# A change to a kernel

A Trainium2 kernel in raw Bass. Each change is traced through the code before it is run; then its result is given, and at the end why.

## The inputs

The reference program's inputs, by name, type and shape:

~~~text
x: float32 [128, 64, 128]
ctx_1024: float32 [128, 64, 128]
L0_xattn_Wk_w: float32 [128, 128]
L0_xattn_Wk_b: float32 [128]
L0_xattn_Wq_w: float32 [128, 128]
L0_xattn_Wq_b: float32 [128]
L0_xattn_Wv_w: float32 [128, 128]
L0_xattn_Wv_b: float32 [128]
L0_xattn_Wo_w: float32 [128, 128]
L0_xattn_Wo_b: float32 [128]
L0_ffn_qweights: int32 [6, 128, 128]
L0_ffn_scales: float32 [6, 128, 8]
L0_ffn_biases: float32 [6, 128]
L0_ffn_lora_a: float32 [6, 32, 128]
L0_ffn_lora_b: float32 [6, 128, 32]
L0_ffn_ln_gamma: float32 [3, 128]
L0_ffn_ln_beta: float32 [3, 128]
~~~

## The kernel

This version passes the check below. Parts that the changes do not touch are left out, as marked.

~~~python
from contextlib import ExitStack
import concourse.bass as bass
from concourse import mybir
F32 = mybir.dt.float32
F16 = mybir.dt.float16
BF16 = mybir.dt.bfloat16
I32 = mybir.dt.int32
ALU = mybir.AluOpType
ACT = mybir.ActivationFunctionType
AX_X = mybir.AxisListType.X
BATCH, SEQ, D = 128, 64, 128
HEADS = 16
DH = D // HEADS
TOKENS = BATCH * SEQ
P = 128
TILE = P
CHUNK = 512
TPC = CHUNK // TILE
NCHUNK = TOKENS // CHUNK
PPC = CHUNK // (2 * SEQ)
GROUPS = 4
SLOTS = HEADS // GROUPS
TERMS = 4
GROUP = 16
NSC = D // GROUP
RANK = 32
NLIN = 6
NBLK = 3
EPS = 1e-5
SCALE = 1.0 / (DH ** 0.5)
STACK_DMAS = TERMS * SLOTS + TERMS
ROW_BQ, ROW_BK, ROW_BV, ROW_BO = 0, 1, 2, 3
ROW_BL = 4
ROW_GAMMA = ROW_BL + NLIN
ROW_BETA = ROW_GAMMA + NBLK
NROWS = ROW_BETA + NBLK
BIAS_ROWS = [ROW_BV, ROW_BO, ROW_BL, ROW_BL + 2, ROW_BL + 4]
STAGES = 8
EARLY = {13: (0,), 14: (1, 2), 16: (3, 4)}
FIRST_STEP = 5
def build(nc, x, ctx_in, wk, bk, wq, bq, wv, bv, wo, bo, qw, qs, qb, la, lb, gamma, beta, out):
    x_t = x.rearrange("b s d -> (b s) d").rearrange("(c t p) d -> c p t d", t=TPC, p=P)
    ctx_t = ctx_in.rearrange("b s d -> (b s) d").rearrange("(c t p) d -> c p t d", t=TPC, p=P)
    out_t = out.rearrange("b s d -> (b s) d").rearrange("(c t p) d -> c p t d", t=TPC, p=P)
    x_pt = x.rearrange("b s d -> (b s) d").rearrange("(c t p) d -> p c t d", t=TPC, p=P)
    parts_dram = nc.dram_tensor("qk_parts", [NCHUNK, 2, 2, P, CHUNK], F16, kind="Internal").ap()
    with ExitStack() as es:
        def sb(name, shape, dt=F32):
            return es.enter_context(nc.sbuf_tensor(name, shape, dt))
        def ps(name, shape, dt=F32):
            return es.enter_context(nc.psum_tensor(name, shape, dt))
        def sem(name):
            return es.enter_context(nc.semaphore(name))
        ident = sb("ident", [P, P])
        ident_bf = sb("ident_bf", [P, P], BF16)
        neg_ident = sb("neg_ident", [P, P], F16)
        minus_half = sb("minus_half", [P, 2 * TPC])
        w_in = {k: sb("w_in_" + k, [P, P]) for k in "qkvo"}
        rows = sb("rows", [NROWS, P])
        rows_h = sb("rows_h", [NROWS, P])
# ... lines 61 to 64 left out
        w_t = {k: sb("w_t_" + k, [P, P]) for k in "qkv"}
        wo_split = sb("wo_split", [P, 2, 2, P])
        wo_t = sb("wo_t", [P, 2, 2, P])
        cols = sb("cols", [P, NROWS])
        cols_h = sb("cols_h", [P, NROWS])
        row_mid = sb("row_mid", [NROWS, P], BF16)
        row_r1 = sb("row_r1", [NROWS, P])
        row_r2 = sb("row_r2", [NROWS, P])
        bias3 = sb("bias3", [P, P], BF16)
        pick = sb("pick", [P, NROWS], BF16)
        pick_a = sb("pick_a", [P, NROWS])
        pick_row = sb("pick_row", [P, len(BIAS_ROWS), P], BF16)
# ... lines 77 to 80 left out
        x_all = sb("x_all", [P, NCHUNK, TPC, D])
        ctx_sb = [sb(f"ctx_sb{i}", [P, TPC, D]) for i in range(2)]
# ... lines 83 to 93 left out
        q_stack = [sb(f"q_stack{i}", [P, GROUPS, SLOTS, CHUNK], F16) for i in range(2)]
        v_diag = [sb(f"v_diag{i}", [P, PPC * HEADS * 32]) for i in range(2)]
# ... lines 96 to 113 left out
        work1 = ps("work1", [P, CHUNK])
        bank = [score_ps[0][:, 0:CHUNK], score_ps[0][:, CHUNK:], score_ps[1][:, 0:CHUNK], score_ps[1][:, CHUNK:],
                att_ps[:, :], wo_ps[:, :], work0[:, :], work1[:, :]]
        s_wload = sem("s_wload")
        s_fload = sem("s_fload")
        s_const = sem("s_const")
        s_cast = sem("s_cast")
        s_wperm = sem("s_wperm")
        s_split = sem("s_split")
        s_tr = sem("s_tr")
        s_wready = sem("s_wready")
        s_pick = sem("s_pick")
# ... lines 126 to 129 left out
        s_weff = sem("s_weff")
        s_lint_ps = sem("s_lint_ps")
        s_lint = sem("s_lint")
        s_xin = [sem(f"s_xin{i}") for i in range(3)]
        s_ctxin = [sem(f"s_ctxin{i}") for i in range(2)]
        s_aggr = sem("s_aggr")
        s_bn = sem("s_bn")
        s_stats = sem("s_stats")
        s_rstd = sem("s_rstd")
# ... lines 139 to 174 left out
        def live(c):
            return not isinstance(c, int) or 0 <= c < NCHUNK
        def some(count):
            return not isinstance(count, int) or count > 0
        def query0(pair, b):
            return 256 * (pair // 2) + SEQ * (pair % 2) + TILE * b
# ... lines 181 to 190 left out
        def steps(eng, body):
            for t in range(FIRST_STEP, 8):
                body(t, t % 2)
            with eng.Fori(4, 8) as i:
                body(2 * i, 0)
                body(2 * i + 1, 1)
            for t in range(16, NCHUNK + STAGES - 1):
                body(t, t % 2)
        def first_layer_bank(v, t):
            return bank[6] if isinstance(t, int) and t == 2 else bank[3 - v]
        def transpose_bank(v, t):
            return bank[3] if isinstance(t, int) and t < FIRST_STEP else (None, bank[5], bank[4], bank[3])[v]
        def second_layer_bank(v, t):
            return bank[6] if isinstance(t, int) and t < FIRST_STEP else (None, bank[4], bank[3], bank[6])[v]
        block = es.enter_context(nc.Block())
        @block.sync
        def _(sp):
            for k, src in (("q", wq), ("k", wk)):
                sp.dma_start(w_in[k][:, :], src).then_inc(s_wload, 16)
            for r, src in ((ROW_BQ, bq), (ROW_BK, bk), (ROW_BV, bv), (ROW_BO, bo)):
                sp.dma_start(rows[r:r + 1, :], src.rearrange("(a n) -> a n", a=1)).then_inc(s_wload, 16)
            sp.dma_start(rows[ROW_BL:ROW_BL + NLIN, :], qb).then_inc(s_wload, 16)
            sp.dma_start(rows[ROW_GAMMA:ROW_GAMMA + NBLK, :], gamma).then_inc(s_wload, 16)
            sp.dma_start(rows[ROW_BETA:ROW_BETA + NBLK, :], beta).then_inc(s_wload, 16)
            for k, src in (("v", wv), ("o", wo)):
                sp.dma_start(w_in[k][:, :], src).then_inc(s_wload, 16)
            def chunk(c, par, half):
                if isinstance(c, int) and c == -2:
                    sp.dma_start(x_all[:, 2:, :, :], x_pt[:, 2:, :, :]).then_inc(s_xin[2], 16)
                    sp.dma_start(qw_in[:, :, :], qw.rearrange("l o d -> o l d")).then_inc(s_fload, 16)
                    sp.dma_start(qs_in[:, :, :], qs.rearrange("l o s -> o l s")).then_inc(s_fload, 16)
                    la_rows = la.rearrange("l r d -> (l r) d")
                    sp.dma_start(la_in[0][:, :], la_rows[0:P, :]).then_inc(s_fload, 16)
                    sp.dma_start(la_in[1][:, :], la_rows[P:, :]).then_inc(s_fload, 16)
                    sp.dma_start(lb_in[:, :, :], lb.rearrange("l o r -> o l r")).then_inc(s_fload, 16)
                if live(c + 4):
                    if live(c + 2):
                        sp.wait_ge(s_ctx_ps, c + 3)
                    sp.dma_start(ctx_sb[par][:, :, :], ctx_t[c + 4]).then_inc(s_ctxin[par], 16)
                if live(c + 2):
                    sp.wait_ge(s_q_lo, c + 3)
                    sp.dma_start(parts_dram[c + 2, 0].rearrange("l f t -> f l t"),
                                 parts[par][:, 0, :, :]).then_inc(s_q_out, 16)
                    if live(c):
                        sp.wait_ge(s_scores, PPC * (c + 1))
                    sp.wait_ge(s_k_lo, c + 3)
                    sp.dma_start(parts_dram[c + 2, 1].rearrange("l f t -> f l t"),
                                 parts[par][:, 1, :, :]).then_inc(s_k_out, 16)
                    sp.wait_ge(s_q_out, 16 * (c + 3))
                    for t in range(TERMS):
                        src = parts_dram[c + 2, 0, t % 2].rearrange("(g s j) t -> s j g t", g=GROUPS, s=SLOTS)
                        for s in range(SLOTS):
                            r = 32 * t + DH * s
                            sp.dma_start(q_stack[par][r:r + DH, :, s, :], src[s]).then_inc(s_stack[par], 16)
                    sp.wait_ge(s_k_out, 16 * (c + 3))
                    for t in range(TERMS):
                        sp.dma_start(k_stack[par][32 * t:32 * t + 32, :, :],
                                     parts_dram[c + 2, 1, t // 2].rearrange("(g r) t -> r g t", g=GROUPS)
                                     ).then_inc(s_stack[par], 16)
            sp.dma_start(x_all[:, 0, :, :], x_t[0]).then_inc(s_xin[0], 16)
            sp.dma_start(ctx_sb[0][:, :, :], ctx_t[0]).then_inc(s_ctxin[0], 16)
            sp.dma_start(x_all[:, 1, :, :], x_t[1]).then_inc(s_xin[1], 16)
            def step(t, par):
                k = t - 7
                if live(k):
                    sp.wait_ge(p_out, k + 1)
                    sp.dma_start(out_t[k], x_all[:, k, :, :]).then_inc(s_store, 16)
            chunks(sp, chunk, step)
            steps(sp, step)
            sp.wait_ge(s_store, 16 * NCHUNK)
        @block.gpsimd
        def _(pool):
            nc.gpsimd.memset(ident[:, :], 0.0).then_inc(s_const, 1)
            pool.wait_ge(s_const, 1)
            nc.gpsimd.affine_select(out=ident[:, :], in_=ident[:, :], compare_op=ALU.not_equal, fill=1.0, base=0,
                                    pattern=[[-1, P]], channel_multiplier=1).then_inc(s_const, 1)
            nc.gpsimd.memset(minus_half[:, :], -0.5).then_inc(s_const, 1)
            nc.gpsimd.memset(bias3[:, :], 0.0).then_inc(s_const, 1)
            nc.gpsimd.memset(wo_split[:, :, :, :], 0.0).then_inc(s_const, 1)
            for i in range(2):
                nc.gpsimd.memset(q_stack[i][:, :, :, :].bitcast(F32), 0.0).then_inc(s_const, 1)
            for i in range(2):
                nc.gpsimd.memset(v_diag[i][:, :], 0.0).then_inc(s_const, 1)
            def chunk(c, par, half):
                for p in range(PPC):
                    n = PPC * c + p
                    mc = c - (p == 0)
                    if live(mc):
                        m = n - 1
                        pool.wait_ge(s_rz, m + 1)
                        e = probs[(p - 1) % 4]
                        nc.gpsimd.tensor_tensor(e[:, :, :], e[:, :, :],
                                                rz[(p - 1) % 4][:, :].unsqueeze(1).broadcast_to([P, HEADS, SEQ]),
                                                ALU.mult).then_inc(s_probs, 1)
                    if p == 1 and live(c + 3):
                        pool.wait_ge(s_stats, c + 4)
                        if some(c + 3):
                            pool.wait_ge(s_xln, c + 3)
                        nc.gpsimd.tensor_tensor(rstd[:, :], veps[:, :], minus_half[:, 0:TPC], ALU.pow).then_inc(s_rstd, 1)
                        pool.wait_ge(s_rstd, c + 4)
                        nc.gpsimd.tensor_tensor(nmr[:, :], negmean[:, :], rstd[:, :], ALU.mult).then_inc(s_nmr, 1)
            def norm_scales(b, lo, hi, count):
                pool.wait_ge(p_st[b], count)
                nc.gpsimd.tensor_tensor(rs2[b][:, lo:hi], ve2[b][:, lo:hi], minus_half[:, lo:hi],
                                        ALU.pow).then_inc(p_rs[b], 1)
                pool.wait_ge(p_rs[b], count)
                nc.gpsimd.tensor_tensor(nmr2[b][:, lo:hi], nm2[b][:, lo:hi], rs2[b][:, lo:hi],
                                        ALU.mult).then_inc(p_nmr[b], 1)
            def step(t, par):
                if live(t) or live(t - 6):
                    if live(t - 7):
                        pool.wait_ge(p_z[3], t - 6)
                    norm_scales(0, 0 if live(t) else TPC, 2 * TPC if live(t - 6) else TPC, t + 1)
                if live(t - 4) or live(t - 2):
                    if live(t - 5):
                        pool.wait_ge(p_z[2], t - 4)
                    if live(t - 3):
                        pool.wait_ge(p_z[1], t - 2)
                    norm_scales(1, 0 if live(t - 4) else TPC, 2 * TPC if live(t - 2) else TPC, t - 1)
                if live(t):
                    if some(t - 1):
                        pool.wait_ge(p_zt[0], t - 1)
                    nc.gpsimd.tensor_tensor(z[0][par][:, :, :], x_all[:, t, :, :],
                                            rs2[0][:, 0:TPC].unsqueeze(2).broadcast_to([P, TPC, D]),
                                            ALU.mult).then_inc(p_z0, 1)
                    pool.wait_ge(p_nmr[0], t + 1)
                    pool.wait_ge(p_z0, t + 1)
                    nc.gpsimd.tensor_tensor(z[0][par][:, :, :], z[0][par][:, :, :],
                                            nmr2[0][:, 0:TPC].unsqueeze(2).broadcast_to([P, TPC, D]),
                                            ALU.add).then_inc(p_z[0], 1)
            chunks(pool, chunk, step)
            steps(pool, step)
        @block.vector
        def _(dve):
            dve.wait_ge(s_const, 2)
            nc.vector.tensor_copy(ident_bf[:, :], ident[:, :]).then_inc(s_cast, 1)
            nc.vector.tensor_scalar(neg_ident[:, :], ident[:, :], -1.0, None, ALU.mult).then_inc(s_cast, 1)
            nc.vector.tensor_tensor(pick_a[:, :], ident[:, 0:NROWS], ident[:, 32:32 + NROWS], ALU.add).then_inc(s_pick, 1)
            dve.wait_ge(s_pick, 1)
            nc.vector.tensor_tensor(pick[:, :], pick_a[:, :], ident[:, 64:64 + NROWS], ALU.add).then_inc(s_pick, 1)
            dve.wait_ge(s_pick, 2)
            for i, r in enumerate(BIAS_ROWS):
                nc.vector.tensor_copy(pick_row[:, i, :], pick[:, r:r + 1].broadcast_to([P, P])).then_inc(s_pick, 1)
            dve.wait_ge(s_wload, 16 * 11)
            dve.wait_ge(s_const, 5)
            wo_cols = w_in["o"][:, :].rearrange("p (j o u) -> p o u j", o=2, u=8)
            for o in range(2):
                for b in range(2):
                    dst = wo_split[:, o, b, :].rearrange("p (u b j) -> p b u j", u=8, b=2)
                    nc.vector.tensor_copy(dst[:, b], wo_cols[:, o]).then_inc(s_wperm, 1)
            nc.vector.tensor_copy(rows_h[:, :].rearrange("p (h j) -> p h j", j=DH),
                                  rows[:, :].rearrange("p (j h) -> p h j", j=DH)).then_inc(s_wperm, 1)
            nc.vector.tensor_copy(bias3[0:NROWS, :], rows[:, :]).then_inc(s_split, 1)
            dve.wait_ge(s_split, 1)
            nc.vector.tensor_tensor(row_r1[:, :], rows[:, :], bias3[0:NROWS, :], ALU.subtract).then_inc(s_split, 1)
            dve.wait_ge(s_split, 2)
            nc.vector.tensor_copy(bias3[32:32 + NROWS, :], row_r1[:, :]).then_inc(s_split, 1)
            nc.vector.tensor_copy(row_mid[:, :], row_r1[:, :]).then_inc(s_split, 1)
            dve.wait_ge(s_split, 4)
            nc.vector.tensor_tensor(row_r2[:, :], row_r1[:, :], row_mid[:, :],
                                    ALU.subtract).then_inc(s_split, 1)
            dve.wait_ge(s_split, 5)
            nc.vector.tensor_copy(bias3[64:64 + NROWS, :], row_r2[:, :]).then_inc(s_split, 1)
            def feed_forward_weights():
                dve.wait_ge(s_fload, 16 * 5)
                nc.vector.tensor_scalar(w_deq[:, :, :], qw_in[:, :, :], 1.0 / 7.5, -1.0, ALU.mult,
                                        ALU.add).then_inc(s_deq, 1)
                dve.wait_ge(s_deq, 1)
                nc.vector.tensor_tensor(
                    w_deq[:, :, :].rearrange("p l (s e) -> p (l s) e", e=GROUP),
                    w_deq[:, :, :].rearrange("p l (s e) -> p (l s) e", e=GROUP),
                    qs_in[:, :, :].rearrange("p l s -> p (l s)").unsqueeze(2).broadcast_to([P, NLIN * NSC, GROUP]),
                    ALU.mult).then_inc(s_deq, 1)
                dve.wait_ge(s_lbt_ps, 2)
                nc.vector.tensor_copy(lb_t[0][:, :], bank[4][:, 0:P]).then_inc(s_lbt, 1)
                nc.vector.tensor_copy(lb_t[1][:, :], bank[5][0:2 * RANK, 0:P]).then_inc(s_lbt, 1)
                dve.wait_ge(s_deq, 2)
                for i in range(NLIN):
                    dve.wait_ge(s_lora, i + 1)
                    nc.vector.tensor_tensor(w_eff[:, i, :], bank[i % 4][:, 0:P] if i < 4 else bank[i][:, 0:P],
                                            w_deq[:, i, :], ALU.add).then_inc(s_weff, 1)
            def combine(k, bn_done, step_done, used, done, st, ag, ve, nm):
                dve.wait_ge(bn_done, k + 1)
                nc.vector.tensor_tensor(ag[:, 0, :], st[:, :, 1], st[:, :, 4], ALU.add)
                nc.vector.scalar_tensor_tensor(ag[:, 1, :], st[:, :, 2], EPS * D, st[:, :, 5], ALU.add, ALU.add)
                nc.vector.tensor_tensor(ag[:, 2, :], st[:, :, 1], st[:, :, 4], ALU.subtract).then_inc(step_done, 1)
                dve.wait_ge(step_done, 2 * k + 1)
                nc.vector.scalar_tensor_tensor(ag[:, 3, :], ag[:, 2, :], 0.25, ag[:, 2, :], ALU.mult,
# ... lines 379 to 383 left out
                nc.vector.scalar_tensor_tensor(ve[:, :], ag[:, 1, :], 1.0 / D, ag[:, 3, :], ALU.mult,
                                               ALU.add).then_inc(done, 1)
            def chunk(c, par, half):
                if isinstance(c, int) and c == -1:
                    feed_forward_weights()
                for p in range(PPC):
                    n = PPC * c + p
                    if live(c):
                        dve.wait_ge(s_scores, n + 1)
                        if some(n - 1):
                            dve.wait_ge(s_shifted, n - 1)
                        nc.vector.tensor_reduce(negmax[p % 2][:, :],
                                                score_ps[p % 2][:, :].rearrange("p (h k) -> p k h", k=SEQ),
                                                AX_X, ALU.max, negate=True).then_inc(s_negmax, 1)
                    if p == 1 and live(c + 3):
                        if isinstance(c, int) and c + 3 < 3:
                            dve.wait_ge(s_xin[c + 3], 16)
                        for t in range(TPC):
                            ins = nc.vector.bn_stats(stats[:, t, :], x_all[:, c + 3, t, :])
                        ins.then_inc(s_bn, 1)
                        combine(c + 3, s_bn, s_aggr, s_nmr, s_stats, stats, agg, veps, negmean)
                    mc = c - (p == 0)
                    if live(mc):
                        m = n - 1
                        q = (p - 1) % 2
                        dve.wait_ge(s_exp, m + 1)
                        nc.vector.tensor_reduce(zsum[q][:, :], probs[(p - 1) % 4][:, :, :].rearrange("p h k -> p k h"),
                                                AX_X, ALU.add).then_inc(s_zsum, 1)
                        dve.wait_ge(s_zsum, m + 1)
                        if some(m - 3):
                            dve.wait_ge(s_probs, m - 3)
                        nc.vector.reciprocal(rz[(p - 1) % 4][:, :], zsum[q][:, :]).then_inc(s_rz, 1)
                    if p == 3 and live(c - 2):
                        dve.wait_ge(s_wo, c - 1)
                        nc.vector.tensor_tensor(x_all[:, c - 2, :, :],
                                                wo_ps[:, :].rearrange("p (t d) -> p t d", t=TPC),
                                                x_all[:, c - 2, :, :], ALU.add).then_inc(s_x2, 1)
            def batch_stats(b, lo, hi, count):
                combine(count - 1, p_bn[b], p_mv[b], p_nmr[b], p_st[b], st2[b][:, lo:hi, :], ag2[b][:, :, lo:hi],
                        ve2[b][:, lo:hi], nm2[b][:, lo:hi])
            def step(t, par):
                if isinstance(t, int) and t <= FIRST_STEP:
                    dve.wait_ge(s_x2, t + 1 if t < FIRST_STEP else NCHUNK)
                if live(t):
                    for i in range(TPC):
                        ins = nc.vector.bn_stats(st2[0][:, i, :], x_all[:, t, i, :])
                if live(t - 6):
                    dve.wait_ge(p_y[3], t - 5)
                    for i in range(TPC):
                        ins = nc.vector.bn_stats(st2[0][:, TPC + i, :], bank[0][:, TILE * i:TILE * (i + 1)])
                if live(t) or live(t - 6):
                    ins.then_inc(p_bn[0], 1)
                    batch_stats(0, 0 if live(t) else TPC, 2 * TPC if live(t - 6) else TPC, t + 1)
                if live(t - 4):
                    dve.wait_ge(p_y[2], t - 3)
                    for i in range(TPC):
                        ins = nc.vector.bn_stats(st2[1][:, i, :], bank[1][:, TILE * i:TILE * (i + 1)])
                if live(t - 2):
                    dve.wait_ge(p_y[1], t - 1)
                    for i in range(TPC):
                        ins = nc.vector.bn_stats(st2[1][:, TPC + i, :], first_layer_bank(1, t)[:, TILE * i:TILE * (i + 1)])
                if live(t - 4) or live(t - 2):
                    ins.then_inc(p_bn[1], 1)
                    batch_stats(1, 0 if live(t - 4) else TPC, 2 * TPC if live(t - 2) else TPC, t - 1)
                for v, k in ((3, t - 7), (2, t - 5), (1, t - 3)):
                    if live(k):
                        q = (par - 2 * v - 1) % 2
                        dve.wait_ge(p_c[v], k + 1)
                        if v == 3:
                            if some(k):
                                dve.wait_ge(p_ht, k)
                        elif some(k - 1):
                            dve.wait_ge(p_h[v + 1], k - 1)
                        nc.vector.scalar_tensor_tensor(h[v][0 if v == 3 else q][:, :], second_layer_bank(v, t),
                                                       cols[:, ROW_BL + 2 * v - 1:ROW_BL + 2 * v],
                                                       h[v - 1][q][:, :], ALU.add, ALU.add).then_inc(p_h[v], 1)
                if live(t - 7):
                    k = t - 7
                    dve.wait_ge(p_ht, k + 1)
                    nc.vector.tensor_tensor(x_all[:, k, :, :], bank[5].rearrange("p (t d) -> p t d", t=TPC),
                                            x_all[:, k, :, :], ALU.add).then_inc(p_out, 1)
            chunks(dve, chunk, step)
            steps(dve, step)
        @block.scalar
        def _(act):
            for i, k in enumerate("qkv"):
                act.wait_ge(s_tr, i + 1)
                nc.scalar.activation(w_t[k][:, :].rearrange("p (h j) -> p h j", j=DH),
                                     bank[i][:, 0:P].rearrange("p (j h) -> p h j", j=DH), ACT.Copy).then_inc(s_wready, 1)
            act.wait_ge(s_tr, 4)
            nc.scalar.activation(cols[:, :], bank[3][:, 0:NROWS], ACT.Copy).then_inc(s_wready, 1)
            nc.scalar.activation(cols_h[:, :], bank[3][:, NROWS:2 * NROWS], ACT.Copy).then_inc(s_wready, 1)
            act.wait_ge(s_tr, 5)
            nc.scalar.activation(wo_t[:, :, :, :].rearrange("p o b n -> p (o b n)"), bank[4], ACT.Copy).then_inc(s_wready, 1)
            act.wait_ge(s_wready, 6)
            def feed_forward_weights():
                for i in range(NLIN):
                    act.wait_ge(s_lint_ps, i + 1)
                    nc.scalar.activation(lin_t[:, i, :], bank[i][:, 0:P] if i < 4 else bank[i % 4][:, P:2 * P],
                                         ACT.Copy).then_inc(s_lint, 1)
            def chunk(c, par, half):
                if isinstance(c, int) and c == -1:
                    feed_forward_weights()
                def exponentials(p):
                    n = PPC * c + p
                    act.wait_ge(s_shifted, n + 1)
                    if some(n - 3):
                        act.wait_ge(s_pv, n - 3)
                    nc.scalar.activation(probs[p][:, :, :].rearrange("p h k -> p (h k)"), score_ps[p % 2][:, :],
                                         ACT.Exp, scale=SCALE).then_inc(s_exp, 1)
                if live(c):
                    exponentials(0)
                if live(c + 2):
                    act.wait_ge(s_ctx_ps, c + 3)
                    if some(c + 1):
                        act.wait_ge(s_v_ps, c + 1)
                    nc.scalar.activation(ctx_tr[par][:, :], work1[:, :], ACT.Copy).then_inc(s_ctx_t, 1)
                    act.wait_ge(s_xln_ps, c + 3)
                    if some(c + 2):
                        act.wait_ge(s_q_ps, c + 2)
                    nc.scalar.activation(xln_t[:, :], work0[:, :], ACT.Copy).then_inc(s_xln_t, 1)
                if live(c):
                    exponentials(1)
                if live(c + 2):
                    act.wait_ge(s_q_ps, c + 3)
                    if some(c + 1):
                        act.wait_ge(s_q_out, 16 * (c + 1))
                    nc.scalar.activation(parts[par][:, 0, 0, :], work0[:, :], ACT.Identity,
                                         bias=cols_h[:, ROW_BQ:ROW_BQ + 1]).then_inc(s_q_hi, 1)
                    act.wait_ge(s_q_rest, c + 3)
                    nc.scalar.activation(parts[par][:, 0, 1, :], work0[:, :], ACT.Identity,
                                         bias=cols_h[:, ROW_BQ:ROW_BQ + 1]).then_inc(s_q_lo, 1)
                if live(c - 1):
                    act.wait_ge(s_pv, PPC * c)
                    if some(c - 2):
                        act.wait_ge(s_wo, c - 2)
                    nc.scalar.activation(att_t[1 - par][:, :, :].rearrange("p o t -> p (o t)"), att_ps[:, :],
                                         ACT.Copy).then_inc(s_att_t, 1)
                if live(c):
                    exponentials(2)
                if live(c + 2):
# ... lines 525 to 527 left out
                    nc.scalar.activation(parts[par][:, 1, 0, :], work1[:, :], ACT.Identity,
                                         bias=cols_h[:, ROW_BK:ROW_BK + 1]).then_inc(s_k_hi, 1)
                    act.wait_ge(s_k_rest, c + 3)
                    nc.scalar.activation(parts[par][:, 1, 1, :], work1[:, :], ACT.Identity,
                                         bias=cols_h[:, ROW_BK:ROW_BK + 1]).then_inc(s_k_lo, 1)
                if live(c):
                    exponentials(3)
                if live(c + 1):
                    act.wait_ge(s_v_ps, c + 2)
                    if live(c - 1):
                        act.wait_ge(s_pv, PPC * c)
                    elif isinstance(c, int) and c == -1:
                        act.wait_ge(s_const, 9)
                    for b in range(2):
                        dst = v_diag[1 - par][SEQ * b:SEQ * (b + 1), :].rearrange("p (u a e) -> p u a e", a=4, e=16)
# ... lines 543 to 562 left out
            def step(t, par):
                for v, k in ((3, t - 7), (2, t - 5), (1, t - 3)):
                    if live(k):
                        act.wait_ge(p_zt[v], k + 1)
                        if some(k):
                            act.wait_ge(p_c[v], k)
                        nc.scalar.activation(g[v - 1][:, :], transpose_bank(v, t), ACT.Gelu,
                                             bias=cols[:, ROW_BETA + v - 1:ROW_BETA + v],
                                             scale=cols[:, ROW_GAMMA + v - 1:ROW_GAMMA + v]).then_inc(p_g[v], 1)
                if live(t - 6):
                    normalise(3, t - 6, 0, TPC, t + 1, bank[0])
                if live(t - 4):
                    normalise(2, t - 4, 1, 0, t - 1, bank[1])
                if live(t - 2):
                    normalise(1, t - 2, 1, TPC, t - 1, first_layer_bank(1, t))
                if live(t - 1):
                    k = t - 1
                    act.wait_ge(p_zt[0], k + 1)
                    if some(k - 1):
                        act.wait_ge(p_h[1], k - 1)
                    nc.scalar.activation(h[0][(par - 1) % 2][:, :], bank[7], ACT.Copy).then_inc(p_h[0], 1)
            chunks(act, chunk, step)
            steps(act, step)
        @block.tensor
        def _(pe):
            pe.wait_ge(s_const, 2)
            pe.wait_ge(s_wload, 16 * 11)
            for i, k in enumerate("qkv"):
                nc.tensor.transpose(bank[i][:, 0:P], w_in[k][:, :], ident[:, :]).then_inc(s_tr, 1)
            pe.wait_ge(s_wperm, 5)
            nc.tensor.transpose(bank[3][:, 0:NROWS], rows[:, :], ident[0:NROWS, 0:NROWS])
            nc.tensor.transpose(bank[3][:, NROWS:2 * NROWS], rows_h[:, :],
                                ident[0:NROWS, 0:NROWS]).then_inc(s_tr, 1)
            for o in range(2):
                for b in range(2):
                    ins = nc.tensor.transpose(bank[4][:, P * (2 * o + b):P * (2 * o + b + 1)], wo_split[:, o, b, :],
                                              ident[:, :])
            ins.then_inc(s_tr, 1)
            pe.wait_ge(s_wready, 6)
            pe.wait_ge(s_cast, 2)
            pe.wait_ge(s_pick, 2 + len(BIAS_ROWS))
            pe.wait_ge(s_split, 6)
            def feed_forward_weights():
                pe.wait_ge(s_fload, 16 * 5)
                lb_cols = lb_in[:, :, :].rearrange("p l r -> p (l r)")
                nc.tensor.transpose(bank[4][:, 0:P], lb_cols[:, 0:P], ident[:, :]).then_inc(s_lbt_ps, 1)
                nc.tensor.transpose(bank[5][0:2 * RANK, 0:P], lb_cols[:, P:], ident[:, :]).then_inc(s_lbt_ps, 1)
                pe.wait_ge(s_lbt, 2)
                for i in range(NLIN):
                    r = RANK * (i % 4)
                    nc.tensor.matmul(bank[i][:, 0:P], lb_t[i // 4][r:r + RANK, :], la_in[i // 4][r:r + RANK, :],
                                     start=True, stop=True).then_inc(s_lora, 1)
                for i in range(NLIN):
                    pe.wait_ge(s_weff, i + 1 if i < 4 else NLIN)
                    if i >= 4:
                        pe.wait_ge(s_lint, i - 3)
                    nc.tensor.transpose(bank[i][:, 0:P] if i < 4 else bank[i % 4][:, P:2 * P], w_eff[:, i, :],
                                        ident[:, :]).then_inc(s_lint_ps, 1)
            def bias_rows(dst, which, head_major=False):
                src = bias3[:, :].rearrange("p (j h) -> p h j", j=DH) if head_major else bias3[:, :]
                src = src.unsqueeze(1).broadcast_to([P, TPC] + list(src.shape[1:]))
                nc.tensor.matmul(dst, pick_row[:, which, :], src, start=True, stop=False, skip_group_check=True)
            def project_out(t, att):
                b, u = t % 2, t // 2
                for o in range(2):
                    ins = nc.tensor.matmul(wo_ps[:, TILE * t:TILE * (t + 1)], att[:, o, TILE * u:TILE * (u + 1)],
                                           wo_t[:, o, b, :], start=False, stop=o == 1, skip_group_check=True)
                return ins
            def chunk(c, par, half):
                if isinstance(c, int) and c == -1:
                    feed_forward_weights()
                for p in range(PPC):
                    n = PPC * c + p
                    mc, mp = (c, p + 1) if p < 3 else (c + 1, 0)
                    if live(mc):
                        m = n + 1
                        mpar = mp % 2
                        mb = par if p < 3 else 1 - par
                        if mp == 0:
                            mh = half if par == 0 else half + 1
                            pe.wait_ge(s_stack[mb], 16 * STACK_DMAS * (mh + 1))
                            if isinstance(c, int) and c == -1:
                                pe.wait_ge(s_lint, NLIN)
                        if some(m - 1):
                            pe.wait_ge(s_exp, m - 1)
# ... lines 648 to 734 left out
            def transpose_z(v, k, dst, i=0):
                pe.wait_ge(p_z[v], k + 1)
                for t in range(TPC):
                    ins = nc.tensor.transpose(dst[:, TILE * t:TILE * (t + 1)], z[v][i][:, t, :], ident[:, :])
                ins.then_inc(p_zt[v], 1)
            def first_layer(v, hk, dst):
                bias_rows(dst, 1 + v)
                for t in range(TPC):
                    ins = nc.tensor.matmul(dst[:, TILE * t:TILE * (t + 1)], hk[:, TILE * t:TILE * (t + 1)],
                                           lin_t[:, 2 * v - 2, :], start=False, stop=True, skip_group_check=True)
                ins.then_inc(p_y[v], 1)
            def step(t, par):
                if isinstance(t, int):
                    if t == 1:
                        pe.wait_ge(s_k_lo, NCHUNK)
                    elif t == 2:
                        pe.wait_ge(s_v, NCHUNK)
                    elif t == 3:
                        pe.wait_ge(s_exp, PPC * NCHUNK)
                    elif t == FIRST_STEP:
                        pe.wait_ge(s_x2, NCHUNK)
                for v, k in ((3, t - 6), (2, t - 4), (1, t - 2)):
                    if live(k):
                        pe.wait_ge(p_h[v - 1], k + 1)
                        if some(k):
                            pe.wait_ge(p_z[v], k)
                        first_layer(v, h[v - 1][(par - 2 * v) % 2], first_layer_bank(v, t))
                if live(t - 7):
                    if live(t - 6):
                        pe.wait_ge(p_h[2], t - 5)
                    transpose_z(3, t - 7, transpose_bank(3, t))
                if live(t - 5):
                    if live(t - 4):
                        pe.wait_ge(p_h[1], t - 3)
                    transpose_z(2, t - 5, transpose_bank(2, t))
                if live(t - 3):
                    if live(t - 8):
                        pe.wait_ge(p_out, t - 7)
                    transpose_z(1, t - 3, transpose_bank(1, t))
                if live(t - 1):
                    if some(t - 1):
                        pe.wait_ge(p_h[0], t - 1)
                    transpose_z(0, t - 1, bank[7], 1 - par)
                for v, k in ((3, t - 7), (2, t - 5), (1, t - 3)):
                    if live(k):
                        pe.wait_ge(p_g[v], k + 1)
                        if some(k):
                            pe.wait_ge(p_h[v], k)
                        nc.tensor.matmul(second_layer_bank(v, t), lin_t[:, 2 * v - 1, :], g[v - 1][:, :], start=True,
                                         stop=True).then_inc(p_c[v], 1)
                if live(t - 7):
                    pe.wait_ge(p_h[3], t - 6)
                    if live(t - 8):
                        pe.wait_ge(p_out, t - 7)
                    for i in range(TPC):
                        ins = nc.tensor.transpose(bank[5][:, TILE * i:TILE * (i + 1)],
                                                  h[3][0][:, TILE * i:TILE * (i + 1)], ident[:, :])
                    ins.then_inc(p_ht, 1)
            chunks(pe, chunk, step)
            steps(pe, step)
_INS = ["x", "ctx_1024", "L0_xattn_Wk_w", "L0_xattn_Wk_b", "L0_xattn_Wq_w", "L0_xattn_Wq_b", "L0_xattn_Wv_w",
        "L0_xattn_Wv_b", "L0_xattn_Wo_w", "L0_xattn_Wo_b", "L0_ffn_qweights", "L0_ffn_scales", "L0_ffn_biases",
        "L0_ffn_lora_a", "L0_ffn_lora_b", "L0_ffn_ln_gamma", "L0_ffn_ln_beta"]
def kernel(**inputs):
# ... lines 799 to 804 left out
    for name in _INS:
        a = _np.ascontiguousarray(inputs[name])
        arrays[f"in_{name}"] = a
        args.append(nc.dram_tensor(f"in_{name}", a.shape, _mybir.dt.from_np(a.dtype), kind="ExternalInput").ap())
    args.append(nc.dram_tensor("out_0", (BATCH, SEQ, D), F32, kind="ExternalOutput").ap())
# ... lines 810 to 813 left out
~~~

## The check

Each version is built for the chip and then run in the instruction-level simulator with its race detector on. The run must end, and the outputs must be finite and agree with the reference within bounds. A version can fail by a data race, a semaphore race, a deadlock, NaN or inf, wrong values, a read of memory that it has not written, or a refusal by the build. The simulator fills memory that was never written with NaN and refuses most reads of bytes that still belong to an earlier tile. The race detector takes semaphore waits and drains, with what follows from them, as order. Queue order serves between TensorE's matmuls and transposes, except in the row-tile case below; on another engine it does not order a compute instruction's write after an earlier compute instruction's read, whatever the distance. It also counts as data races, when nothing orders them, two engines on one PSUM bank and 32-partition quadrant, reads included; two matmuls from different row tiles of one tiling mode into one bank and quadrant; and two Pool instructions in which different Q7 cores both read or both write the same 16 partitions, the cores being counted from each operand's start partition. A wait on an engine's compute instruction covers its earlier compute instructions. Most reads of SBUF or PSUM bytes last written under another tensor's name are refused, padding included.

## Change 1, to the kernel above

~~~diff
--- before.py
+++ after.py
@@ -114,7 +114,9 @@
         work1 = ps("work1", [P, CHUNK])
         bank = [score_ps[0][:, 0:CHUNK], score_ps[0][:, CHUNK:], score_ps[1][:, 0:CHUNK], score_ps[1][:, CHUNK:],
                 att_ps[:, :], wo_ps[:, :], work0[:, :], work1[:, :]]
-        s_wload = sem("s_wload")
+        s_qk_load = sem("s_qk_load")
+        s_row_load = sem("s_row_load")
+        s_vo_load = sem("s_vo_load")
         s_fload = sem("s_fload")
         s_const = sem("s_const")
         s_cast = sem("s_cast")
@@ -130,7 +132,7 @@
         s_weff = sem("s_weff")
         s_lint_ps = sem("s_lint_ps")
         s_lint = sem("s_lint")
-        s_xin = [sem(f"s_xin{i}") for i in range(3)]
+        s_xin = [sem(f"s_xin{i}") for i in range(4)]
         s_ctxin = [sem(f"s_ctxin{i}") for i in range(2)]
         s_aggr = sem("s_aggr")
         s_bn = sem("s_bn")
@@ -205,18 +207,21 @@
         block = es.enter_context(nc.Block())
         @block.sync
         def _(sp):
+            sp.dma_start(x_all[:, 0, :, :], x_t[0]).then_inc(s_xin[0], 16)
             for k, src in (("q", wq), ("k", wk)):
-                sp.dma_start(w_in[k][:, :], src).then_inc(s_wload, 16)
+                sp.dma_start(w_in[k][:, :], src).then_inc(s_qk_load, 16)
+            sp.dma_start(ctx_sb[0][:, :, :], ctx_t[0]).then_inc(s_ctxin[0], 16)
             for r, src in ((ROW_BQ, bq), (ROW_BK, bk), (ROW_BV, bv), (ROW_BO, bo)):
-                sp.dma_start(rows[r:r + 1, :], src.rearrange("(a n) -> a n", a=1)).then_inc(s_wload, 16)
-            sp.dma_start(rows[ROW_BL:ROW_BL + NLIN, :], qb).then_inc(s_wload, 16)
-            sp.dma_start(rows[ROW_GAMMA:ROW_GAMMA + NBLK, :], gamma).then_inc(s_wload, 16)
-            sp.dma_start(rows[ROW_BETA:ROW_BETA + NBLK, :], beta).then_inc(s_wload, 16)
+                sp.dma_start(rows[r:r + 1, :], src.rearrange("(a n) -> a n", a=1)).then_inc(s_row_load, 16)
+            sp.dma_start(rows[ROW_BL:ROW_BL + NLIN, :], qb).then_inc(s_row_load, 16)
+            sp.dma_start(rows[ROW_GAMMA:ROW_GAMMA + NBLK, :], gamma).then_inc(s_row_load, 16)
+            sp.dma_start(rows[ROW_BETA:ROW_BETA + NBLK, :], beta).then_inc(s_row_load, 16)
+            sp.dma_start(x_all[:, 1, :, :], x_t[1]).then_inc(s_xin[1], 16)
             for k, src in (("v", wv), ("o", wo)):
-                sp.dma_start(w_in[k][:, :], src).then_inc(s_wload, 16)
+                sp.dma_start(w_in[k][:, :], src).then_inc(s_vo_load, 16)
             def chunk(c, par, half):
                 if isinstance(c, int) and c == -2:
-                    sp.dma_start(x_all[:, 2:, :, :], x_pt[:, 2:, :, :]).then_inc(s_xin[2], 16)
+                    sp.dma_start(x_all[:, 2:4, :, :], x_pt[:, 2:4, :, :]).then_inc(s_xin[2], 16)
                     sp.dma_start(qw_in[:, :, :], qw.rearrange("l o d -> o l d")).then_inc(s_fload, 16)
                     sp.dma_start(qs_in[:, :, :], qs.rearrange("l o s -> o l s")).then_inc(s_fload, 16)
                     la_rows = la.rearrange("l r d -> (l r) d")
@@ -237,6 +242,8 @@
                     sp.dma_start(parts_dram[c + 2, 1].rearrange("l f t -> f l t"),
                                  parts[par][:, 1, :, :]).then_inc(s_k_out, 16)
                     sp.wait_ge(s_q_out, 16 * (c + 3))
+                    if isinstance(c, int) and c < 0:
+                        sp.wait_ge(s_const, c + 8)
                     for t in range(TERMS):
                         src = parts_dram[c + 2, 0, t % 2].rearrange("(g s j) t -> s j g t", g=GROUPS, s=SLOTS)
                         for s in range(SLOTS):
@@ -247,9 +254,8 @@
                         sp.dma_start(k_stack[par][32 * t:32 * t + 32, :, :],
                                      parts_dram[c + 2, 1, t // 2].rearrange("(g r) t -> r g t", g=GROUPS)
                                      ).then_inc(s_stack[par], 16)
-            sp.dma_start(x_all[:, 0, :, :], x_t[0]).then_inc(s_xin[0], 16)
-            sp.dma_start(ctx_sb[0][:, :, :], ctx_t[0]).then_inc(s_ctxin[0], 16)
-            sp.dma_start(x_all[:, 1, :, :], x_t[1]).then_inc(s_xin[1], 16)
+                if isinstance(c, int) and c == -1:
+                    sp.dma_start(x_all[:, 4:, :, :], x_pt[:, 4:, :, :]).then_inc(s_xin[3], 16)
             def step(t, par):
                 k = t - 7
                 if live(k):
@@ -265,13 +271,16 @@
             nc.gpsimd.affine_select(out=ident[:, :], in_=ident[:, :], compare_op=ALU.not_equal, fill=1.0, base=0,
                                     pattern=[[-1, P]], channel_multiplier=1).then_inc(s_const, 1)
             nc.gpsimd.memset(minus_half[:, :], -0.5).then_inc(s_const, 1)
-            nc.gpsimd.memset(bias3[:, :], 0.0).then_inc(s_const, 1)
-            nc.gpsimd.memset(wo_split[:, :, :, :], 0.0).then_inc(s_const, 1)
-            for i in range(2):
-                nc.gpsimd.memset(q_stack[i][:, :, :, :].bitcast(F32), 0.0).then_inc(s_const, 1)
-            for i in range(2):
-                nc.gpsimd.memset(v_diag[i][:, :], 0.0).then_inc(s_const, 1)
+            pool.wait_ge(s_const, 3)
             def chunk(c, par, half):
+                if isinstance(c, int) and c == -2:
+                    nc.gpsimd.memset(bias3[:, :], 0.0).then_inc(s_const, 1)
+                    nc.gpsimd.memset(wo_split[:, :, :, :], 0.0).then_inc(s_const, 1)
+                    nc.gpsimd.memset(q_stack[0][:, :, :, :].bitcast(F32), 0.0).then_inc(s_const, 1)
+                if isinstance(c, int) and c == -1:
+                    nc.gpsimd.memset(q_stack[1][:, :, :, :].bitcast(F32), 0.0).then_inc(s_const, 1)
+                    for i in range(2):
+                        nc.gpsimd.memset(v_diag[i][:, :], 0.0).then_inc(s_const, 1)
                 for p in range(PPC):
                     n = PPC * c + p
                     mc = c - (p == 0)
@@ -325,32 +334,34 @@
             dve.wait_ge(s_const, 2)
             nc.vector.tensor_copy(ident_bf[:, :], ident[:, :]).then_inc(s_cast, 1)
             nc.vector.tensor_scalar(neg_ident[:, :], ident[:, :], -1.0, None, ALU.mult).then_inc(s_cast, 1)
-            nc.vector.tensor_tensor(pick_a[:, :], ident[:, 0:NROWS], ident[:, 32:32 + NROWS], ALU.add).then_inc(s_pick, 1)
-            dve.wait_ge(s_pick, 1)
-            nc.vector.tensor_tensor(pick[:, :], pick_a[:, :], ident[:, 64:64 + NROWS], ALU.add).then_inc(s_pick, 1)
-            dve.wait_ge(s_pick, 2)
-            for i, r in enumerate(BIAS_ROWS):
-                nc.vector.tensor_copy(pick_row[:, i, :], pick[:, r:r + 1].broadcast_to([P, P])).then_inc(s_pick, 1)
-            dve.wait_ge(s_wload, 16 * 11)
-            dve.wait_ge(s_const, 5)
-            wo_cols = w_in["o"][:, :].rearrange("p (j o u) -> p o u j", o=2, u=8)
-            for o in range(2):
-                for b in range(2):
-                    dst = wo_split[:, o, b, :].rearrange("p (u b j) -> p b u j", u=8, b=2)
-                    nc.vector.tensor_copy(dst[:, b], wo_cols[:, o]).then_inc(s_wperm, 1)
-            nc.vector.tensor_copy(rows_h[:, :].rearrange("p (h j) -> p h j", j=DH),
-                                  rows[:, :].rearrange("p (j h) -> p h j", j=DH)).then_inc(s_wperm, 1)
-            nc.vector.tensor_copy(bias3[0:NROWS, :], rows[:, :]).then_inc(s_split, 1)
-            dve.wait_ge(s_split, 1)
-            nc.vector.tensor_tensor(row_r1[:, :], rows[:, :], bias3[0:NROWS, :], ALU.subtract).then_inc(s_split, 1)
-            dve.wait_ge(s_split, 2)
-            nc.vector.tensor_copy(bias3[32:32 + NROWS, :], row_r1[:, :]).then_inc(s_split, 1)
-            nc.vector.tensor_copy(row_mid[:, :], row_r1[:, :]).then_inc(s_split, 1)
-            dve.wait_ge(s_split, 4)
-            nc.vector.tensor_tensor(row_r2[:, :], row_r1[:, :], row_mid[:, :],
-                                    ALU.subtract).then_inc(s_split, 1)
-            dve.wait_ge(s_split, 5)
-            nc.vector.tensor_copy(bias3[64:64 + NROWS, :], row_r2[:, :]).then_inc(s_split, 1)
+            def small_weights():
+                nc.vector.tensor_tensor(pick_a[:, :], ident[:, 0:NROWS], ident[:, 32:32 + NROWS], ALU.add).then_inc(s_pick, 1)
+                dve.wait_ge(s_pick, 1)
+                nc.vector.tensor_tensor(pick[:, :], pick_a[:, :], ident[:, 64:64 + NROWS], ALU.add).then_inc(s_pick, 1)
+                dve.wait_ge(s_pick, 2)
+                for i, r in enumerate(BIAS_ROWS):
+                    nc.vector.tensor_copy(pick_row[:, i, :], pick[:, r:r + 1].broadcast_to([P, P])).then_inc(s_pick, 1)
+                dve.wait_ge(s_row_load, 16 * 7)
+                nc.vector.tensor_copy(rows_h[:, :].rearrange("p (h j) -> p h j", j=DH),
+                                      rows[:, :].rearrange("p (j h) -> p h j", j=DH)).then_inc(s_wperm, 1)
+                dve.wait_ge(s_const, 5)
+                nc.vector.tensor_copy(bias3[0:NROWS, :], rows[:, :]).then_inc(s_split, 1)
+                dve.wait_ge(s_split, 1)
+                nc.vector.tensor_tensor(row_r1[:, :], rows[:, :], bias3[0:NROWS, :], ALU.subtract).then_inc(s_split, 1)
+                dve.wait_ge(s_split, 2)
+                nc.vector.tensor_copy(bias3[32:32 + NROWS, :], row_r1[:, :]).then_inc(s_split, 1)
+                nc.vector.tensor_copy(row_mid[:, :], row_r1[:, :]).then_inc(s_split, 1)
+                dve.wait_ge(s_split, 4)
+                nc.vector.tensor_tensor(row_r2[:, :], row_r1[:, :], row_mid[:, :],
+                                        ALU.subtract).then_inc(s_split, 1)
+                dve.wait_ge(s_split, 5)
+                nc.vector.tensor_copy(bias3[64:64 + NROWS, :], row_r2[:, :]).then_inc(s_split, 1)
+                dve.wait_ge(s_vo_load, 16 * 2)
+                wo_cols = w_in["o"][:, :].rearrange("p (j o u) -> p o u j", o=2, u=8)
+                for o in range(2):
+                    for b in range(2):
+                        dst = wo_split[:, o, b, :].rearrange("p (u b j) -> p b u j", u=8, b=2)
+                        nc.vector.tensor_copy(dst[:, b], wo_cols[:, o]).then_inc(s_wperm, 1)
             def feed_forward_weights():
                 dve.wait_ge(s_fload, 16 * 5)
                 nc.vector.tensor_scalar(w_deq[:, :, :], qw_in[:, :, :], 1.0 / 7.5, -1.0, ALU.mult,
@@ -384,10 +395,12 @@
                 nc.vector.scalar_tensor_tensor(ve[:, :], ag[:, 1, :], 1.0 / D, ag[:, 3, :], ALU.mult,
                                                ALU.add).then_inc(done, 1)
             def chunk(c, par, half):
-                if isinstance(c, int) and c == -1:
-                    feed_forward_weights()
+                if isinstance(c, int) and c == -2:
+                    small_weights()
                 for p in range(PPC):
                     n = PPC * c + p
+                    if isinstance(c, int) and c == -1 and p == 3:
+                        feed_forward_weights()
                     if live(c):
                         dve.wait_ge(s_scores, n + 1)
                         if some(n - 1):
@@ -398,6 +411,8 @@
                     if p == 1 and live(c + 3):
                         if isinstance(c, int) and c + 3 < 3:
                             dve.wait_ge(s_xin[c + 3], 16)
+                        if isinstance(c, int) and c + 3 == 4:
+                            dve.wait_ge(s_xin[3], 16)
                         for t in range(TPC):
                             ins = nc.vector.bn_stats(stats[:, t, :], x_all[:, c + 3, t, :])
                         ins.then_inc(s_bn, 1)
@@ -466,24 +481,27 @@
             steps(dve, step)
         @block.scalar
         def _(act):
-            for i, k in enumerate("qkv"):
-                act.wait_ge(s_tr, i + 1)
-                nc.scalar.activation(w_t[k][:, :].rearrange("p (h j) -> p h j", j=DH),
+            def transposed(i):
+                act.wait_ge(s_tr, (1, 2, 4)[i])
+                nc.scalar.activation(w_t["qkv"[i]][:, :].rearrange("p (h j) -> p h j", j=DH),
                                      bank[i][:, 0:P].rearrange("p (j h) -> p h j", j=DH), ACT.Copy).then_inc(s_wready, 1)
-            act.wait_ge(s_tr, 4)
-            nc.scalar.activation(cols[:, :], bank[3][:, 0:NROWS], ACT.Copy).then_inc(s_wready, 1)
-            nc.scalar.activation(cols_h[:, :], bank[3][:, NROWS:2 * NROWS], ACT.Copy).then_inc(s_wready, 1)
-            act.wait_ge(s_tr, 5)
-            nc.scalar.activation(wo_t[:, :, :, :].rearrange("p o b n -> p (o b n)"), bank[4], ACT.Copy).then_inc(s_wready, 1)
-            act.wait_ge(s_wready, 6)
+            transposed(0)
+            transposed(1)
             def feed_forward_weights():
                 for i in range(NLIN):
                     act.wait_ge(s_lint_ps, i + 1)
                     nc.scalar.activation(lin_t[:, i, :], bank[i][:, 0:P] if i < 4 else bank[i % 4][:, P:2 * P],
                                          ACT.Copy).then_inc(s_lint, 1)
             def chunk(c, par, half):
+                if isinstance(c, int) and c == -2:
+                    act.wait_ge(s_tr, 3)
+                    nc.scalar.activation(cols[:, :], bank[3][:, 0:NROWS], ACT.Copy).then_inc(s_wready, 1)
+                    nc.scalar.activation(cols_h[:, :], bank[3][:, NROWS:2 * NROWS], ACT.Copy).then_inc(s_wready, 1)
                 if isinstance(c, int) and c == -1:
-                    feed_forward_weights()
+                    transposed(2)
+                    act.wait_ge(s_tr, 5)
+                    nc.scalar.activation(wo_t[:, :, :, :].rearrange("p o b n -> p (o b n)"), bank[4],
+                                         ACT.Copy).then_inc(s_wready, 1)
                 def exponentials(p):
                     n = PPC * c + p
                     act.wait_ge(s_shifted, n + 1)
@@ -508,6 +526,8 @@
                     act.wait_ge(s_q_ps, c + 3)
                     if some(c + 1):
                         act.wait_ge(s_q_out, 16 * (c + 1))
+                    if isinstance(c, int) and c == -2:
+                        act.wait_ge(s_wready, 4)
                     nc.scalar.activation(parts[par][:, 0, 0, :], work0[:, :], ACT.Identity,
                                          bias=cols_h[:, ROW_BQ:ROW_BQ + 1]).then_inc(s_q_hi, 1)
                     act.wait_ge(s_q_rest, c + 3)
@@ -530,6 +550,8 @@
                     act.wait_ge(s_k_rest, c + 3)
                     nc.scalar.activation(parts[par][:, 1, 1, :], work1[:, :], ACT.Identity,
                                          bias=cols_h[:, ROW_BK:ROW_BK + 1]).then_inc(s_k_lo, 1)
+                if isinstance(c, int) and c == -1:
+                    feed_forward_weights()
                 if live(c):
                     exponentials(3)
                 if live(c + 1):
@@ -586,24 +608,29 @@
         @block.tensor
         def _(pe):
             pe.wait_ge(s_const, 2)
-            pe.wait_ge(s_wload, 16 * 11)
-            for i, k in enumerate("qkv"):
+            pe.wait_ge(s_qk_load, 16 * 2)
+            for i, k in enumerate("qk"):
                 nc.tensor.transpose(bank[i][:, 0:P], w_in[k][:, :], ident[:, :]).then_inc(s_tr, 1)
-            pe.wait_ge(s_wperm, 5)
+            pe.wait_ge(s_wperm, 1)
             nc.tensor.transpose(bank[3][:, 0:NROWS], rows[:, :], ident[0:NROWS, 0:NROWS])
             nc.tensor.transpose(bank[3][:, NROWS:2 * NROWS], rows_h[:, :],
                                 ident[0:NROWS, 0:NROWS]).then_inc(s_tr, 1)
-            for o in range(2):
-                for b in range(2):
-                    ins = nc.tensor.transpose(bank[4][:, P * (2 * o + b):P * (2 * o + b + 1)], wo_split[:, o, b, :],
-                                              ident[:, :])
-            ins.then_inc(s_tr, 1)
-            pe.wait_ge(s_wready, 6)
+            pe.wait_ge(s_wready, 2)
             pe.wait_ge(s_cast, 2)
-            pe.wait_ge(s_pick, 2 + len(BIAS_ROWS))
-            pe.wait_ge(s_split, 6)
+            def value_and_output_weights():
+                pe.wait_ge(s_vo_load, 16 * 2)
+                nc.tensor.transpose(bank[2][:, 0:P], w_in["v"][:, :], ident[:, :]).then_inc(s_tr, 1)
+                pe.wait_ge(s_wperm, 5)
+                for o in range(2):
+                    for b in range(2):
+                        ins = nc.tensor.transpose(bank[4][:, P * (2 * o + b):P * (2 * o + b + 1)],
+                                                  wo_split[:, o, b, :], ident[:, :])
+                ins.then_inc(s_tr, 1)
             def feed_forward_weights():
                 pe.wait_ge(s_fload, 16 * 5)
+                pe.wait_ge(s_wready, 6)
+                pe.wait_ge(s_pick, 2 + len(BIAS_ROWS))
+                pe.wait_ge(s_split, 6)
                 lb_cols = lb_in[:, :, :].rearrange("p l r -> p (l r)")
                 nc.tensor.transpose(bank[4][:, 0:P], lb_cols[:, 0:P], ident[:, :]).then_inc(s_lbt_ps, 1)
                 nc.tensor.transpose(bank[5][0:2 * RANK, 0:P], lb_cols[:, P:], ident[:, :]).then_inc(s_lbt_ps, 1)
@@ -630,9 +657,11 @@
                 return ins
             def chunk(c, par, half):
                 if isinstance(c, int) and c == -1:
-                    feed_forward_weights()
+                    value_and_output_weights()
                 for p in range(PPC):
                     n = PPC * c + p
+                    if isinstance(c, int) and c == -1 and p == 3:
+                        feed_forward_weights()
                     mc, mp = (c, p + 1) if p < 3 else (c + 1, 0)
                     if live(mc):
                         m = n + 1
~~~

### Trace

1. The diff, hunk by hunk.
- `s_wload` splits into `s_qk_load`, `s_row_load`, `s_vo_load`; `s_xin` grows to four.
- SP: `x_all` chunks 0 and 1 and `ctx_sb[0]` load among the weights; the bulk load splits into `2:4` on `s_xin[2]` at c=-2 and `4:` on `s_xin[3]` at c=-1; a wait `s_const, c + 8` precedes the `q_stack` DMAs.
- Pool: memsets of `bias3`, `wo_split`, `q_stack[0]` move to c=-2; `q_stack[1]` and `v_diag` to c=-1; `pool.wait_ge(s_const, 3)` is new.
- DVE: constants become `small_weights` at c=-2, with the `rows_h` copy now first on `s_wperm`; feed-forward weights move to p=3 of c=-1; `s_xin[3]` is awaited at c=1.
- ACT: q and k copies stay in front; `cols` and `cols_h` at c=-2; v and `wo_t` at c=-1; feed-forward copies before `exponentials(3)`.
- PE: q, k and rows transposes first; v and wo at the start of c=-1 (banks 2, 4); feed-forward at p=3, carrying the `s_wready`, `s_pick` and `s_split` waits.

2. Load counts. The old `16 * 11` covered 2+4+3+2 DMAs. Now q,k make 2 (32), rows 4+3=7 (112), v,o 2 (32). Each wait asks for the full total, so no partial completion of several DMAs can meet it, the hazard that the Trainium skill's "DMA: Bandwidth & Descriptors" page describes for a shared semaphore. PE reads `w_in` q,k after 32. It reads `rows` after `pe.wait_ge(s_wperm, 1)`, whose sole possible first increment is the DVE `rows_h` copy, itself after `s_row_load, 16 * 7`. `w_in["v"]` and `w_in["o"]` each have a direct `s_vo_load` wait.

3. `s_const` by hand: ident memset 1, affine 2, `minus_half` 3, `bias3` 4, `wo_split` 5, `q_stack[0]` 6, `q_stack[1]` 7, `v_diag` 8 and 9. SP asks 6 at c=-2 (par 0, `q_stack[0]`) and 7 at c=-1 (par 1, `q_stack[1]`). DVE asks 5 before writing `bias3` and, later in the same function, `wo_split`. ACT's existing `s_const, 9` stands before the first `v_diag` write at c=-1. Every increment comes from Pool, so no other engine can satisfy a count. The Pool `pow` reads `minus_half` after 3.

4. Do the delayed memsets create a cycle? At c=-3 Pool wants `s_stats` 1; DVE reaches that from `s_xin[0]` without `small_weights`. Pool then issues 4, 5 and 6 at the start of c=-2, before its `s_stats` 2 wait. DVE, held in `small_weights` on `s_const` 5, is released. At c=-1 Pool first needs to finish c=-2, where `s_xln` 1 is needed; the normalising lines are left out, but that chunk's rstd and nmr already exist by then. No visible wait points back to memset 7.

5. PE's preamble now waits for a DVE instruction inside c=-2. Does DVE c=-3 need PE? `live(c)` and `live(mc)` are false at -3; only statistics of chunk 0 run, and their partner is Pool. `small_weights` names only DMA, Pool and its own semaphores. So `s_wperm` 1 arrives. The PE wait `s_wready, 2` is met by ACT's `transposed(0)` and `transposed(1)`, placed before ACT's chunks, on `s_tr` 1 and 2.

6. `s_tr` sequence on PE: q 1, k 2, rows pair 3, v 4, wo 5. ACT asks `(1, 2, 4)[i]`, 3 for `cols`, and 5 for `wo_t`. `s_wready`: q 1, k 2, `cols` 3, `cols_h` 4, v 5, `wo_t` 6. `cols_h` as bias is read first under `act.wait_ge(s_wready, 4)` at c=-2. The K bias follows it. Later `cols` reads by ACT follow the same wait, which also covers count 3. DVE's `cols` reads occur only after waits on `p_c`, whose matmuls follow ACT's gelu, so they are ordered through ACT.

7. PSUM. The v transpose writes bank 2 and wo writes bank 4 at c=-1, both unread by others before. Feed-forward starts with `pe.wait_ge(s_wready, 6)`, so ACT has finished reading banks 0 to 4 before `lb` goes to 4 and 5 and lora to 0 to 5. Scores of pair 0 write banks 0 and 1 after `s_lint, NLIN`; PE waited `s_weff` 6 before transposes 4 and 5, so DVE's bank reads are closed. The projections of the early chunks use `work0` and `work1`, banks 6 and 7, away from all of these.

8. Could the feed-forward move close a cycle? PE p=3: needs `s_fload` 80 (issued by SP at the head of c=-2), `s_wready` 6, `s_lbt` 2. DVE reaches its own p=3 after chunk 2 statistics, which want `s_xin[2]` and Pool. Pool c=-1 wants `s_stats` 3, from chunk 2's statistics, and `s_xln` 2, from chunk 1 work. For `i >= 4` PE waits `s_lint` 1 and 2, so ACT must have reached its feed-forward block, after `s_k_lo`. That needs `s_k_rest` 2 from PE before PE p=3. The emitting line is left out. ACT has q work after `exponentials(1)`, k after `exponentials(2)` and V after `exponentials(3)`, which fits k on PE in p=2, but it is not printed.

9. V weights. The V product of chunk 0 reads `w_t["v"]`, `pick_row` and `bias3`; their waits stand in the p=3 block. ACT takes `s_v_ps` 1 after `exponentials(3)`, which fits a V product in PE's p=3, after that block. If it stood in p=2, it would come before that block; the deciding lines are left out. `wo_t` is first used for attention output of chunk 0, which needs probabilities and so comes later.

10. At c=-1 ACT begins with `transposed(2)`, waiting on PE's start of c=-1. Could PE still be in c=-2 and need ACT c=-1? Before the change ACT's feed-forward block stood at this same place against PE's at the start of c=-1, with the same direction of waiting (`s_lint_ps` from PE), so PE's c=-2 needs nothing of ACT c=-1.

11. `x_all`. Chunks 2 and 3 belong to `s_xin[2]`, awaited at c=-1 by `c + 3 < 3`. Chunk 4 is read at c=1, with the guard `isinstance(c, int) and c + 3 == 4`. Is c=1 an integer or a loop value? `chunks` is left out, yet `live(c - 2)` returns true for any loop value, and at a loop c of 1 DVE would address `x_all` chunk -1. So the loop starts at 2 or above and c=1 is static. Chunks 5 to 15 follow behind the same wait. The Pool and normalising reads depend on `s_stats`. SP issues the `4:` load at the end of c=-1, needing `s_k_out` 32 and nothing from c=1.

12. Operands and space. No buffer or operand shape is new on an engine; three semaphores are added net, and no tensor. The `4:` load has 48 runs per partition of 512 bytes, far under 65,535 per engine. The DVE reorder keeps each read behind `s_pick` and `s_split` waits: 1, 2, 4, 5 match.

13. Weighing. No printed line shows a fault. The riskiest accesses are the PE reads of `w_t["v"]`, `pick_row` and `bias3`, closed by `pe.wait_ge(s_wready, 6)` and its two neighbours in p=3 provided that V is emitted there, and the `x_all` chunk 4 read, closed by `dve.wait_ge(s_xin[3], 16)`. What remains open is the hidden PE placement of k_rest and V; a misplacement could give a deadlock or a data race. The forecast is a pass.

Verdict before the run: it passes the check (chance of passing: 84 in 100).

### Result

The version passed the check.

## Why change 1 passed

A near version failed with a data race:

~~~text
RaceCondition: Single-core race (core 0)
READ(minus_half) without proper synchronization with prior op WRITE(minus_half) which is Pool instruction #8, but this READ is only synchronized with Pool instructions through #7.
Prior Instruction I-480 :  PL Memset out=[dt.float32@minus_half_set:[[8, 128], [1, 8]]] mode=Const constant=3204448256  update:S[s_const]++1
Current Instruction I-482 :  PL TensorTensor wait:S[s_stats]>=1 out=[dt.float32@rstd_set:[[4, 128], [1, 4]]] in=[dt.float32@veps_set:[[4, 128], [1, 4]], dt.float32@minus_half_set:[[8, 128], [1, 4]]] op=AluOpType.pow  update:S[s_rstd]++1
  F
~~~

From that version to this one:

~~~diff
--- before.py
+++ after.py
@@ -272,4 +272,5 @@
                                     pattern=[[-1, P]], channel_multiplier=1).then_inc(s_const, 1)
             nc.gpsimd.memset(minus_half[:, :], -0.5).then_inc(s_const, 1)
+            pool.wait_ge(s_const, 3)
             def chunk(c, par, half):
                 if isinstance(c, int) and c == -2:
~~~

The easiest break is Pool's first `pow`, which reads `minus_half` at c=-3. Pool's own memset, the third `s_const` increment, writes that buffer.

In the old kernel DVE passed `dve.wait_ge(s_const, 5)` before any chunk. Pool's wait on `s_stats` >= 1 therefore implied that the memset had completed. Change 1 moves that DVE wait into `small_weights()` at c=-2, after the chunk 0 statistics. The only `s_const` wait DVE has passed by then is `s_const, 2`, so `s_stats` no longer carries count 3.

`pool.wait_ge(s_const, 3)` restores the order directly. The near version lacks only that line. Its message pairs I-480, the Memset of `minus_half`, with I-482, the TensorTensor `pow` waiting `S[s_stats]>=1`. It calls the memset Pool instruction #8 and says the read is synchronized only through #7.

The deciding rule comes from the message: Pool's issue order alone did not order this read after the write. The GPSIMD reference gives stale data for a read of partitions that a different core wrote. Here both operands span 128 partitions, and it states no such case for one core. Harm on a chip is unclear; not run.

The reads that step 13 ranks stand behind full counts, `s_wready` 6, `s_pick` 7, `s_split` 6 and `s_xin[3]` 16, the first three provided that the V product follows the p=3 block, which is not printed.

The trace in hindsight. The forecast was right. Step 3 touches the deciding place in one sentence, "The Pool `pow` reads `minus_half` after 3." That is true, but it does not observe that the old protection, DVE's `s_const` 5 carried by `s_stats`, had gone. Step 13 ranks other accesses as the riskiest.

Steps 4, 8 and 9 rested partly on left-out lines: the normalising lines, the emission of `s_k_rest`, and the place of the V product. The pass settles, for the simulator, that these give no deadlock and no reported race. It does not show in which p the V product is emitted. Step 10 leans on the passing kernel's order of waits, and the run bears it out.

To carry over. When a wait is moved past the first chunk's work, list what later waits had inherited through it, including a Pool instruction's read of a constant that Pool itself wrote, and find a wait or an explicit drain that still covers each.
